# Batched equality masks with a two-slot row buffer, later waits for the layer-0 edge loads, and a reordered layer-1 node blend

A Trainium2 kernel in raw Bass, reviewed for correctness before it was run.

## The reference

~~~python
import numpy as np
import jax
import jax.numpy as jnp
def _softmax(x, axis=-1):
    return jax.nn.softmax(x, axis=axis)
def _gelu(x):
    return jax.nn.gelu(x, approximate=True)
def _silu(x):
    return jax.nn.silu(x)
def _sigmoid(x):
    return jax.nn.sigmoid(x)
def _layernorm(x, axis=-1, eps=1e-05):
    m = jnp.mean(x, axis=axis, keepdims=True)
    v = jnp.var(x, axis=axis, keepdims=True)
    return (x - m) / jnp.sqrt(v + eps)
def _scatter_add(tgt, idx, src, axis=0):
    return tgt.at[idx].add(src)
def _segment_sum(src, seg, n):
    return jax.ops.segment_sum(src, seg, n)
kernel_name = 'mk_gnn_preln_d2_gnn_r64_205209'
def setup_inputs(seed: int=0):
    np.random.seed(seed)
    _w = jnp.asarray
    def _rec_inputs():
        import jax
        import jax.numpy as jnp
        _gk = jax.random.key(seed)
        x = -0.0005121 + 1.001 * jax.random.normal(jax.random.fold_in(_gk, 1), (50000, 64), jnp.float32)
        src = jax.random.randint(jax.random.fold_in(_gk, 2), (25000,), 0, 50000, jnp.int32)
        dst = jnp.minimum((50000 * jax.random.uniform(jax.random.fold_in(_gk, 3), (25000,)) ** 2.0).astype(jnp.int32), 49999)
        _o = jnp.argsort(dst, stable=True)
        src = src[_o]
        dst = dst[_o]
        edge_attr_64 = -9.77346e-05 + 0.999888 * jax.random.normal(jax.random.fold_in(_gk, 12), (25000, 64), jnp.float32)
        edge_type_4 = jax.random.randint(jax.random.fold_in(_gk, 13), (25000,), 0, 4, jnp.int32)
        return (x, src, dst, edge_attr_64, edge_type_4)
    x, src, dst, edge_attr_64, edge_type_4 = _rec_inputs()
    def _L0_gnn_setup():
        import jax, jax.numpy as jnp
        import numpy as np
        N_NODES = 50000
        N_EDGES = 12500
        NDIM_IN = 64
        EDIMS = 64
        NDIM_OUT = 64
        key = jax.random.key(seed)
        ks = jax.random.split(key, 8)
        nfeats = jax.random.normal(ks[0], (N_NODES, NDIM_IN), dtype=jnp.float32)
        efeats = jax.random.normal(ks[1], (N_EDGES, EDIMS), dtype=jnp.float32)
        src = jax.random.randint(ks[2], (N_EDGES,), 0, N_NODES, dtype=jnp.int64 if jax.config.jax_enable_x64 else jnp.int32)
        dst = jax.random.randint(ks[3], (N_EDGES,), 0, N_NODES, dtype=jnp.int64 if jax.config.jax_enable_x64 else jnp.int32)
        scale_msg = 1.0 / np.sqrt(NDIM_IN + EDIMS)
        scale_app = 1.0 / np.sqrt(NDIM_IN + NDIM_OUT)
        W_msg_w = jax.random.normal(ks[4], (NDIM_OUT, NDIM_IN + EDIMS), dtype=jnp.float32) * scale_msg
        W_msg_b = jax.random.normal(ks[5], (NDIM_OUT,), dtype=jnp.float32) * scale_msg
        W_apply_w = jax.random.normal(ks[6], (NDIM_OUT, NDIM_IN + NDIM_OUT), dtype=jnp.float32) * scale_app
        W_apply_b = jax.random.normal(ks[7], (NDIM_OUT,), dtype=jnp.float32) * scale_app
        return {'nfeats': nfeats, 'efeats': efeats, 'src': src, 'dst': dst, 'W_msg_w': W_msg_w, 'W_msg_b': W_msg_b, 'W_apply_w': W_apply_w, 'W_apply_b': W_apply_b}
    _L0_gnn_all = _L0_gnn_setup()
    _L0_gnn_in = {k: v for k, v in _L0_gnn_all.items() if k in ('W_msg_w', 'W_msg_b', 'W_apply_w', 'W_apply_b')}
    del _L0_gnn_all
    def _L1_gnn_setup():
        import jax, jax.numpy as jnp
        import numpy as np
        N_NODES = 50000
        N_EDGES = 12500
        DIM = 64
        N_ETYPES = 4
        N_STEPS = 5
        def _gru_cell(a, h, w_ih, w_hh, b_ih, b_hh):
            gi = a @ w_ih.T + b_ih
            gh = h @ w_hh.T + b_hh
            i_r, i_z, i_n = jnp.split(gi, 3, axis=-1)
            h_r, h_z, h_n = jnp.split(gh, 3, axis=-1)
            r = jax.nn.sigmoid(i_r + h_r)
            z = jax.nn.sigmoid(i_z + h_z)
            n = jnp.tanh(i_n + r * h_n)
            return (1.0 - z) * n + z * h
        key = jax.random.key(seed)
        ks = jax.random.split(key, 10)
        feat = jax.random.normal(ks[0], (N_NODES, DIM), dtype=jnp.float32)
        src = jax.random.randint(ks[1], (N_EDGES,), 0, N_NODES, dtype=jnp.int32)
        dst = jax.random.randint(ks[2], (N_EDGES,), 0, N_NODES, dtype=jnp.int32)
        etypes = jax.random.randint(ks[3], (N_EDGES,), 0, N_ETYPES, dtype=jnp.int32)
        gain = float(np.sqrt(2.0))
        std = gain * float(np.sqrt(2.0 / (DIM + DIM)))
        W = jax.random.normal(ks[4], (N_ETYPES, DIM, DIM), dtype=jnp.float32) * std
        b = jnp.zeros((N_ETYPES, DIM), dtype=jnp.float32)
        bound = 1.0 / float(np.sqrt(DIM))
        w_ih = jax.random.uniform(ks[5], (3 * DIM, DIM), minval=-bound, maxval=bound, dtype=jnp.float32)
        w_hh = jax.random.uniform(ks[6], (3 * DIM, DIM), minval=-bound, maxval=bound, dtype=jnp.float32)
        b_ih = jax.random.uniform(ks[7], (3 * DIM,), minval=-bound, maxval=bound, dtype=jnp.float32)
        b_hh = jax.random.uniform(ks[8], (3 * DIM,), minval=-bound, maxval=bound, dtype=jnp.float32)
        return {'feat': feat, 'W': W, 'b': b, 'w_ih': w_ih, 'w_hh': w_hh, 'b_ih': b_ih, 'b_hh': b_hh, 'src': src, 'dst': dst, 'etypes': etypes}
    _L1_gnn_all = _L1_gnn_setup()
    _L1_gnn_in = {k: v for k, v in _L1_gnn_all.items() if k in ('W', 'b', 'w_ih', 'w_hh', 'b_ih', 'b_hh')}
    del _L1_gnn_all
    return {'x': x, 'src': src, 'dst': dst, 'edge_attr_64': edge_attr_64, 'edge_type_4': edge_type_4, 'L0_gnn_W_msg_w': _L0_gnn_in['W_msg_w'], 'L0_gnn_W_msg_b': _L0_gnn_in['W_msg_b'], 'L0_gnn_W_apply_w': _L0_gnn_in['W_apply_w'], 'L0_gnn_W_apply_b': _L0_gnn_in['W_apply_b'], 'L1_gnn_W': _L1_gnn_in['W'], 'L1_gnn_b': _L1_gnn_in['b'], 'L1_gnn_w_ih': _L1_gnn_in['w_ih'], 'L1_gnn_w_hh': _L1_gnn_in['w_hh'], 'L1_gnn_b_ih': _L1_gnn_in['b_ih'], 'L1_gnn_b_hh': _L1_gnn_in['b_hh']}
def reference(x, src, dst, edge_attr_64, edge_type_4, L0_gnn_W_msg_w, L0_gnn_W_msg_b, L0_gnn_W_apply_w, L0_gnn_W_apply_b, L1_gnn_W, L1_gnn_b, L1_gnn_w_ih, L1_gnn_w_hh, L1_gnn_b_ih, L1_gnn_b_hh):
    import jax
    import jax.numpy as jnp
    def _L0_gnn_ref(nfeats, efeats, src, dst, W_msg_w, W_msg_b, W_apply_w, W_apply_b):
        import jax, jax.numpy as jnp
        import numpy as np
        N_NODES = 50000
        N_EDGES = 12500
        NDIM_IN = 64
        EDIMS = 64
        NDIM_OUT = 64
        src_h = nfeats[src]
        msg_in = jnp.concatenate([src_h, efeats], axis=1)
        m = msg_in @ W_msg_w.T + W_msg_b
        agg = jax.ops.segment_sum(m, dst, num_segments=N_NODES)
        deg = jax.ops.segment_sum(jnp.ones((m.shape[0],), m.dtype), dst, num_segments=N_NODES)
        h_neigh = agg / jnp.maximum(deg, 1.0)[:, None]
        apply_in = jnp.concatenate([nfeats, h_neigh], axis=1)
        return jax.nn.relu(apply_in @ W_apply_w.T + W_apply_b)
    def _L1_gnn_ref(feat, W, b, w_ih, w_hh, b_ih, b_hh, src, dst, etypes):
        import jax, jax.numpy as jnp
        import numpy as np
        N_NODES = 50000
        N_EDGES = 12500
        DIM = 64
        N_ETYPES = 4
        N_STEPS = 5
        def _gru_cell(a, h, w_ih, w_hh, b_ih, b_hh):
            gi = a @ w_ih.T + b_ih
            gh = h @ w_hh.T + b_hh
            i_r, i_z, i_n = jnp.split(gi, 3, axis=-1)
            h_r, h_z, h_n = jnp.split(gh, 3, axis=-1)
            r = jax.nn.sigmoid(i_r + h_r)
            z = jax.nn.sigmoid(i_z + h_z)
            n = jnp.tanh(i_n + r * h_n)
            return (1.0 - z) * n + z * h
        n_nodes = feat.shape[0]
        h = feat
        for _ in range(N_STEPS):
            h_all = jnp.einsum('nd,ted->nte', h, W) + b
            m = h_all[src, etypes]
            a = jax.ops.segment_sum(m, dst, num_segments=n_nodes)
            h = _gru_cell(a, h, w_ih, w_hh, b_ih, b_hh)
        return h
    h = jnp.maximum(_layernorm(x, axis=-1), 0.0)
    x = x + _L0_gnn_ref(h, edge_attr_64, src, dst, L0_gnn_W_msg_w, L0_gnn_W_msg_b, L0_gnn_W_apply_w, L0_gnn_W_apply_b)
    h = jnp.maximum(_layernorm(x, axis=-1), 0.0)
    x = x + _L1_gnn_ref(h, L1_gnn_W, L1_gnn_b, L1_gnn_w_ih, L1_gnn_w_hh, L1_gnn_b_ih, L1_gnn_b_hh, src, dst, edge_type_4)
    return x
_drawn_inputs = setup_inputs
def setup_inputs(seed=0):
    import zlib
    import numpy as np
    out = dict(_drawn_inputs(seed))
    spreads = {'L1_gnn_b': (0.0, 0.1)}
    factors = {}
    for name, (base, spread) in spreads.items():
        noise = np.random.default_rng([zlib.crc32(name.encode()), seed]).standard_normal(out[name].shape)
        drawn = base * np.exp(spread * noise) if base else spread * noise
        out[name] = jnp.asarray(drawn.astype(out[name].dtype))
    for name, factor in factors.items():
        out[name] = (out[name] * factor).astype(out[name].dtype)
    return out
~~~

## The kernel before

This version passed the check below.

Parts that the change does not touch are left out, as marked.

~~~python
import concourse.bass as bass
from concourse import mybir
from contextlib import ExitStack
F32 = mybir.dt.float32
I32 = mybir.dt.int32
BF16 = mybir.dt.bfloat16
U8 = mybir.dt.uint8
ALU = mybir.AluOpType
ACT = mybir.ActivationFunctionType
AX = mybir.AxisListType
P = 128
N = 50000
E = 25000
D = 64
NT = 4
STEPS = 5
EPS = 1e-5
ET = -(-E // P)
Q = 4
NQ = ET // Q
R = 7
NR = NQ // R
BT = N // P
NB = P * BT
TAIL = N - NB
G = 6
NG = BT // G
H = 2 * Q
HL = BT - H * (NQ - 1)
X_RING = 5
ROWS = NB + P * ET
SKIP = 1000000
TAIL_P = E % P
def flat(ap):
    return ap.rearrange("p a b -> p (a b)")
def pipeline(eng, n, lags, back=2, tail=0):
    deep = max(lag for lag, _ in lags)
    for s in range(deep + back):
        for lag, body in lags:
            if s >= lag:
                body(s - lag)
    with eng.Fori(deep + back, n - tail) as s:
        for lag, body in lags:
            body(s - lag)
    for s in range(n - tail, n + deep):
# ... lines 46 to 48 left out
class Steps:
# ... lines 50 to 60 left out
    def end(self):
        assert self.done == self.per, (self.done, self.per)
    def wait(self, eng, it, k=None):
        if isinstance(it, int) and it < 0:
            return
        eng.wait_ge(self.sem, self.per * it + (self.per if k is None else k))
def program(nc, x, edge_attr, dst_col, dst_next, dst_row, prev_last, src_col, slot_node, type_col,
            wm_t, bm, wa_t, ba, wl_t, bl, wih_t, whh_t, bih, bhh, out):
    ctx = ExitStack()
    with ctx:
        def sb(name, shape, dt=F32):
            return ctx.enter_context(nc.sbuf_tensor(name, shape, dt))
        def sem(name):
            return ctx.enter_context(nc.semaphore(name))
        node_row = nc.dram_tensor("node_row", [N, 1], I32, kind="Internal").ap()
        h0_tab = nc.dram_tensor("h0_tab", [N, D], F32, kind="Internal").ap()
        x1_tab = nc.dram_tensor("x1_tab", [ROWS, D], F32, kind="Internal").ap()
        state = [nc.dram_tensor(f"state{k}", [ROWS, D], F32, kind="Internal").ap() for k in range(STEPS)]
# ... lines 79 to 156 left out
        ps = ctx.enter_context(nc.psum_tensor("ps", [P, 8, 512], F32))
# ... lines 158 to 199 left out
        s_held = sem("s_held")
        def hold(eng):
            eng.sem_inc(s_held, 1)
        def gates_a():
# ... lines 204 to 209 left out
        def _(sp):
# ... lines 211 to 235 left out
            load(brow_h[D:D + 1, 0:3 * D], row(bhh))
            load(b3f[:, 0, 0:2 * D], row(bih[0:2 * D]).to_broadcast([3, 2 * D]))
            load(b3f[:, 0, 3 * D:4 * D], row(bih[2 * D:3 * D]).to_broadcast([3, D]))
            load(b3f[:, 1, 0:3 * D], row(bhh).to_broadcast([3, 3 * D]))
            sp.wait_ge(s_setup, 20)
            sp.dma_start(node_row[0:NB, :].rearrange("(p t) a -> p (t a)", t=BT), node_ids[:, :]).then_inc(s_minit, 16)
# ... lines 242 to 246 left out
            W = G * D
# ... lines 248 to 253 left out
                sp.dma_start(h0_v[:, bass.ds(i * W, W)], flat(stage[:, :, :])).then_inc(b0_sth, 16)
            def b0_store_x1(i):
                b0_vc.wait(sp, i, 1)
                sp.dma_start(node_part(x1_tab)[:, bass.ds(i * W, W)], flat(x1b[:, :, :])).then_inc(b0_stx, 16)
            def b0_store_state(i):
                b0_vd.wait(sp, i)
                sp.dma_start(node_part(state[0])[:, bass.ds(i * W, W)], flat(hnew[:, 0:G, :])).then_inc(b0_sts, 16)
            def b0_arrived(s, n):
                if not isinstance(n, int) or n > 0:
                    sp.wait_ge(s, 16 * n)
                    hold(sp)
            pipeline(sp, NG, [(0, lambda i: b0_arrived(b0_ld, i)), (0, b0_load),
                              (2, lambda i: b0_arrived(b0_sth, i)), (2, b0_store_h0),
                              (4, lambda i: b0_arrived(b0_stx, i)), (4, b0_store_x1),
                              (5, lambda i: b0_arrived(b0_sts, i)), (5, b0_store_state)], back=7)
            C = R * Q * P
            def rows_in(r):
                if not isinstance(r, int) or r > 0:
                    sp.wait_ge(s_same, 2 * R * Q * r)
                sp.dma_start(drow[:, :], dst_row[:, bass.ds(r * C, C)].to_broadcast([P, C])).then_inc(s_drow, 16)
            rows_in(0)
            with sp.Fori(1, NR) as r:
                rows_in(r)
            V = Q * D
            def a0_load(i):
                a0_he.wait(sp, i - 4)
                sp.dma_start(nring[:, bass.ds((i % 4) * V, V)], edge_attr[:, bass.ds(i * V, V)]).then_inc(a0_ea, 16)
                sp.wait_ge(a0_ea, 16 * (i + 1))
                hold(sp)
            def a0_store_x1(i):
                a0_upd.wait(sp, i, 5)
                sp.dma_start(slot_part(x1_tab)[:, bass.ds(i * V, V)], flat(x1b[:, 0:Q, :])).then_inc(a0_stx, 16)
                sp.wait_ge(a0_stx, 16 * (i + 1))
                hold(sp)
            def a0_store(i):
                a0_vd.wait(sp, i)
                sp.dma_start(slot_part(state[0])[:, bass.ds(i * V, V)], h_slot[:, bass.ds(i * V, V)]).then_inc(a0_sts, 16)
                sp.wait_ge(a0_sts, 16 * (i + 1))
                hold(sp)
            sp.wait_ge(b0_sth, 16 * NG)
            b0_vd.wait(sp, NG - 1)
            pipeline(sp, NQ, [(0, a0_load), (3, a0_store_x1), (5, a0_store)], back=5)
            for k in range(STEPS):
                last = k == STEPS - 1
                src_t = node_part(state[k])
                dst_t = node_part(out if last else state[k + 1])
                if k == 0:
                    a0_he.wait(sp, NQ - 1)
                    sp.wait_ge(b0_sts, 16 * NG)
                    sp.wait_ge(b0_stx, 16 * NG)
                def cols(i):
                    w = (HL if isinstance(i, int) and i == NQ - 1 else H) * D
                    return bass.ds(i * H * D, w), w
                def b_load(i):
                    it = i + k * NQ
                    b_new.wait(sp, it - 4)
                    hold(sp)
                    c, w = cols(i)
                    sp.dma_start(nring[:, bass.ds((it % 4) * H * D, w)], src_t[:, c]).then_inc(b_ld, 16)
                    if last:
                        if not isinstance(i, int) or i >= 4:
                            sp.wait_ge(b_fin, i - 3)
                        sp.dma_start(xring_b[:, bass.ds((it % 4) * H * D, w)], node_part(x1_tab)[:, c]).then_inc(b_ld1, 16)
                        sp.wait_ge(b_ld1, 16 * (i + 1))
                    sp.wait_ge(b_ld, 16 * (it + 1))
                    hold(sp)
                def b_store(i):
                    it = i + k * NQ
                    if last:
                        sp.wait_ge(b_fin, i + 1)
                    else:
                        b_new.wait(sp, it)
                    c, w = cols(i)
                    sp.dma_start(dst_t[:, c], flat((fin if last else hnew)[:, :, :])[:, 0:w]).then_inc(b_st, 16)
                    sp.wait_ge(b_st, 16 * (it + 1))
                    hold(sp)
                def a_store(i):
                    it = i + k * NQ
# ... lines 332 to 334 left out
                    sp.wait_ge(a_st, 16 * (it + 1))
                    hold(sp)
                pipeline(sp, NQ, [(0, b_load), (2, b_store)] + ([] if last else [(4, a_store)]), back=6, tail=1)
            def f_load(i):
                if not isinstance(i, int):
                    sp.wait_ge(f_v, i - 3)
                sp.dma_start(nring[:, bass.ds((i % 4) * V, V)], slot_part(x1_tab)[:, bass.ds(i * V, V)]).then_inc(f_ld, 16)
# ... lines 342 to 347 left out
            for q in range(R):
                sp.wait_ge(f_sc[q], 16 * Q * NR)
        @block.gpsimd
        def _(pool):
# ... lines 352 to 381 left out
            T = R * Q
            pool.wait_ge(s_prep, 9)
            pool.wait_ge(s_minit, 32)
            def step(ins):
                ins.then_inc(s_pool, 1)
            with pool.Fori(0, NR) as r:
                step(pool.tensor_copy(idx_st[:, 0, :], own_idx[:, bass.ds(r * T, T)]))
                step(pool.tensor_copy(val_st[:, :], slot_row[:, bass.ds(r * T, T)]))
                pool.wait_ge(s_pool, 2 * r + 2)
                hold(pool)
                for t in range(T):
                    pool.indirect_dma_start(out=node_row[:, :],
                                            out_offset=bass.IndirectOffsetOnAxis(ap=idx_st[:, 0, t:t + 1], axis=0),
                                            in_=val_st[:, t:t + 1], in_offset=None,
                                            bounds_check=N - 1, oob_is_err=False).then_inc(s_mset, 16)
                pool.wait_ge(s_mset, 16 * T * (r + 1))
                hold(pool)
            with pool.Fori(0, NR) as r:
                step(pool.tensor_copy(idx_st[:, 0, :], src_i[:, bass.ds(r * T, T)]))
                pool.wait_ge(s_pool, 2 * NR + 2 * r + 1)
                hold(pool)
                for t in range(T):
                    pool.indirect_dma_start(out=val_st[:, t:t + 1], out_offset=None, in_=node_row[:, :],
                                            in_offset=bass.IndirectOffsetOnAxis(ap=idx_st[:, 0, t:t + 1], axis=0)
                                            ).then_inc(s_mget, 16)
                pool.wait_ge(s_mget, 16 * T * (r + 1))
                step(pool.tensor_copy(src_row[:, bass.ds(r * T, T)], val_st[:, :]))
                pool.wait_ge(s_pool, 2 * NR + 2 * r + 2)
                hold(pool)
            pool.dma_start(tail_now[TAIL_P:TAIL_P + TAIL, :], node_row[NB:N, :]).then_inc(s_tailnow, 16)
            pool.wait_ge(b0_sth, 16 * NG)
            pool.wait_ge(s_tail, 32)
            pool.wait_ge(s_same, 2 * ET)
            done = 4 * NR
            def a0_quad_in(r, q):
                i = r * R + q
                for j in range(Q):
                    t = q * Q + j
                    pool.indirect_dma_start(out=xring[:, t * D:(t + 1) * D], out_offset=None, in_=x[:, :],
                                            in_offset=bass.IndirectOffsetOnAxis(ap=idx_st[:, 0, t:t + 1], axis=0)
                                            ).then_inc(a0_g[q], 16)
                    pool.indirect_dma_start(out=ring[:, t * D:(t + 1) * D], out_offset=None, in_=h0_tab[:, :],
                                            in_offset=bass.IndirectOffsetOnAxis(ap=idx_st[:, 1, t:t + 1], axis=0)
                                            ).then_inc(a0_g[q], 16)
            def forward(sems, q, r, per, quad_sem):
                pool.wait_ge(sems[q], per * (r + 1))
                pool.sem_inc(quad_sem, 1)
            def a0_round(r):
                step(pool.tensor_copy(idx_st[:, 0, :], slot_i[:, bass.ds(r * T, T)]))
                step(pool.tensor_copy(idx_st[:, 1, :], src_i[:, bass.ds(r * T, T)]))
                pool.wait_ge(s_pool, done + 2 * r + 2)
                hold(pool)
                for q in range(R):
                    if not isinstance(r, int):
                        a0_upd.wait(pool, (r - 1) * R + q)
                        hold(pool)
                    a0_quad_in(r, q)
                    if q:
                        forward(a0_g, q - 1, r, 32 * Q, a0_quad)
                forward(a0_g, R - 1, r, 32 * Q, a0_quad)
            a0_round(0)
            with pool.Fori(1, NR) as r:
                a0_round(r)
            done += 2 * NR
            pool.wait_ge(b0_sts, 16 * NG)
            for k in range(STEPS):
                if k == 0:
                    pool.wait_ge(a0_sts, 16 * NQ)
                else:
                    pool.wait_ge(a_st, 16 * NQ * k)
                    pool.wait_ge(b_st, 16 * NQ * k)
# ... lines 453 to 489 left out
            for q in range(R):
                pool.wait_ge(f_sc[q], 16 * Q * NR)
        @block.scalar
        def _(act):
# ... lines 494 to 531 left out
            V = Q * D
            def a0_he_in(i):
# ... lines 534 to 536 left out
                a0_he.mark(copy(he[:, :, 0:D], tiles(ring[:, bass.ds((i % R) * V, V)], Q)))
                act.wait_ge(a0_ea, 16 * (i + 1))
                a0_he.mark(copy(he[:, :, D:2 * D], tiles(nring[:, bass.ds((i % 4) * V, V)], Q)))
                a0_he.end()
# ... lines 541 to 574 left out
            for k in range(STEPS):
# ... lines 576 to 588 left out
                def sigmoid_nodes(u):
                    def body(i):
                        b_gate.wait(act, at(i), u + 1)
                        if u == 0:
                            b_sig.begin(act, at(i))
                            b_new.wait(act, at(i) - 1)
                        b_sig.mark(nc.scalar.activation(rz_b[:, u * Q:(u + 1) * Q, :], gates_b()[:, :, 0:2 * D], ACT.Sigmoid))
                    return body
                def tanh_nodes(i):
                    b_pre.wait(act, at(i))
                    b_new.wait(act, at(i) - 1)
                    one(b_tanh, at(i), lambda: nc.scalar.activation(flat(cn_b), flat(pre_b), ACT.Tanh))
                def stage_src(i):
                    act.wait_ge(a_quad, at(i) + 1)
# ... lines 603 to 608 left out
                def type0(i):
                    a_mm.wait(act, at(i))
                    a_res.wait(act, at(i) - 1)
                    one(a_m0, at(i), lambda: copy(m[:, :, :], psf[:, 512:1536].rearrange("p (a t d) -> p a t d", t=NT, d=D)[:, :, 0, :]))
                def hi(i):
                    a_msg.wait(act, at(i))
                    a_agg.wait(act, at(i) - 1)
                    a_cut.begin(act, at(i))
                    a_cut.mark(copy(parts[:, 0, :, 0:D], m[:, :, :]))
                def mid(i):
                    a_res.wait(act, at(i), 1)
                    a_cut.mark(copy(parts[:, 1, :, 0:D], mres[:, :, :]))
                    a_cut.end()
                def stage_slots(i):
                    a_trh.wait(act, at(i) - 1)
                    one(a_stgh, at(i), lambda: copy(flat(stage2[:, :, :]), h_slot[:, bass.ds(i * V, V)]))
                def copy_slots(i):
                    a_trh.wait(act, at(i))
                    a_gate.wait(act, at(i) - 1)
                    one(a_evh, at(i), lambda: copy(stack[D:2 * D, :], ps[0:D, 0, :]))
                def sigmoid_slots(i):
                    a_gate.wait(act, at(i))
                    a_new.wait(act, at(i) - 1)
                    one(a_sig, at(i), lambda: nc.scalar.activation(rz[:, :, :], gates_a()[:, :, 0:2 * D], ACT.Sigmoid))
                def tanh_slots(i):
                    a_pre.wait(act, at(i))
                    one(a_tanh, at(i), lambda: nc.scalar.activation(flat(cn[:, :, :]), flat(pre[:, :, :]), ACT.Tanh))
                pipeline(act, NQ, [(2, hi), (2, stage_slots), (2, tanh_nodes), (2, mid), (3, sigmoid_slots),
                                   (2, copy_slots), (3, tanh_slots), (0, stage_nodes), (1, sigmoid_nodes(0)),
                                   (0, copy_nodes(0)), (0, stage_src), (1, type0), (0, copy_src),
                                   (1, sigmoid_nodes(1)), (0, copy_nodes(1))])
        @block.vector
        def _(dve):
            count = [0]
            def link(ins):
                count[0] += 1
                ins.then_inc(s_prep, 1)
                dve.wait_ge(s_prep, count[0])
            def ln_head(st, u, src, n, p=P):
                wide = lambda a: a.rearrange("p (n o) -> p n o", o=1).to_broadcast([p, n, D])
                st(nc.vector.tensor_reduce(ln_s[0:p, u, 0, 0:n], src, axis=AX.X, op=ALU.add))
                st(nc.vector.tensor_scalar(ln_s[0:p, u, 1, 0:n], ln_s[0:p, u, 0, 0:n], -1.0 / D, None, ALU.mult))
                st(nc.vector.tensor_tensor(ln_c[0:p, u, 0:n, :], src, wide(ln_s[0:p, u, 1, 0:n]), ALU.add))
                st(nc.vector.tensor_tensor(ln_q[0:p, u, 0:n, :], ln_c[0:p, u, 0:n, :], ln_c[0:p, u, 0:n, :], ALU.mult))
            def ln_sum(u, n, p=P):
                return nc.vector.tensor_reduce(ln_s[0:p, u, 2, 0:n], ln_q[0:p, u, 0:n, :], axis=AX.X, op=ALU.add)
            def ln_inv(u, n, p=P):
                return nc.vector.reciprocal(ln_s[0:p, u, 4, 0:n], ln_s[0:p, u, 3, 0:n])
            def ln_out(u, dst, n, p=P):
                wide = ln_s[0:p, u, 4, 0:n].rearrange("p (n o) -> p n o", o=1).to_broadcast([p, n, D])
                return nc.vector.scalar_tensor_tensor(dst, ln_c[0:p, u, 0:n, :], 0.0, wide, ALU.max, ALU.mult)
            dve.wait_ge(s_tail, 16)
            ln_head(link, 0, x1b[0:TAIL, 0:1, :], 1, TAIL)
# ... lines 662 to 665 left out
            dve.wait_ge(s_const, 16 * len(consts))
            link(nc.vector.tensor_tensor(last_f[:, :], dst_i[:, :], dstn_i[:, :], ALU.is_equal))
            link(nc.vector.scalar_tensor_tensor(own_idx[:, :], last_f[:, :], float(SKIP), dst_i[:, :], ALU.mult, ALU.add))
            link(nc.vector.tensor_copy(dst_f[:, :], dst_i[:, :]))
            link(nc.vector.tensor_copy(prev_f[:, :], prev_i[:, :]))
            for t in range(3):
                link(nc.vector.tensor_scalar(tmask[:, t, :], type_i[:, :], float(t + 1), None, ALU.is_equal))
            dve.wait_ge(s_setup, 24)
            link(nc.vector.tensor_tensor(wh[D:D + 1, :], brow_i[D:D + 1, 0:3 * D], brow_h[D:D + 1, 0:3 * D], ALU.add))
            link(nc.vector.tensor_tensor(b3acc[:, 0, :], b3f[:, 0, :], b3f[:, 1, :], ALU.add))
            link(nc.vector.tensor_copy(b3part[:, 0, :], b3acc[:, 0, :]))
            link(nc.vector.tensor_tensor(b3acc[:, 1, :], b3acc[:, 0, :], b3part[:, 0, :], ALU.subtract))
            link(nc.vector.tensor_copy(b3part[:, 1, :], b3acc[:, 1, :]))
            link(nc.vector.tensor_tensor(b3acc[:, 0, :], b3acc[:, 1, :], b3part[:, 1, :], ALU.subtract))
            link(nc.vector.tensor_scalar(b3acc[:, 1, :], b3part[:, 0, :], ident[0:3, 0:1], None, ALU.mult))
            link(nc.vector.scalar_tensor_tensor(b3acc[:, 1, :], b3part[:, 1, :], ident[0:3, 1:2], b3acc[:, 1, :], ALU.mult, ALU.add))
            link(nc.vector.scalar_tensor_tensor(bias3[0:3, :], b3acc[:, 0, :], ident[0:3, 2:3], b3acc[:, 1, :], ALU.mult, ALU.add))
            dve.wait_ge(s_tail, 32)
            W = G * D
# ... lines 685 to 689 left out
            def xs(i):
                return tiles(nring[:, bass.ds((i % X_RING) * W, W)], G)
            def stored(s, i):
                if not isinstance(i, int) or i > 0:
                    dve.wait_ge(s, 16 * i)
            def b0_sum1(i):
# ... lines 696 to 718 left out
                b0_vb.mark(ln_out(0, stage[:, :, :], G))
                b0_vb.end()
            def b0_centre1(i):
                b0_vd.wait(dve, i - 1)
                b0_sq1.wait(dve, i - 1)
                ln_centre(b0_vc, 1, x1b, G)
                b0_vc.end()
            def b0_centre0(i):
                b0_va.begin(dve, i)
                dve.wait_ge(b0_ld, 16 * (i + 1))
                b0_vb.wait(dve, i - 1)
                ln_centre(b0_va, 0, xs(i), G)
                b0_va.end()
            pipeline(dve, NG, [(4, b0_sum1), (1, b0_sum0), (3, b0_x1), (4, b0_out1), (1, b0_out0),
                               (3, b0_centre1), (0, b0_centre0)])
            T = R * Q
            with dve.Fori(0, NR) as r:
                dve.wait_ge(s_drow, 16 * (r + 1))
                hold(dve)
                with dve.Fori(0, T) as t:
                    g = r * T + t
                    nc.vector.tensor_scalar(same[:, bass.ds(g * P, P)], drow[:, bass.ds(t * P, P)],
                                            dst_f[:, bass.ds(g, 1)], None, ALU.is_equal).then_inc(s_same, 1)
                    nc.vector.tensor_scalar(cont[:, bass.ds(g * P, P)], drow[0:D + 1, bass.ds(t * P, P)],
                                            prev_f[:, bass.ds(g, 1)], None, ALU.is_equal).then_inc(s_same, 1)
            dve.wait_ge(s_same, 2 * ET)
            V = Q * D
            dve.wait_ge(b0_stx, 16 * NG)
            dve.wait_ge(b0_sts, 16 * NG)
            link(nc.vector.memset(aggT, 0.0))
            link(nc.vector.memset(stack[:, :], 0.0))
            def xq(i):
                return tiles(xring[:, bass.ds((i % R) * V, V)], Q)
            def a0_sum1(i):
                a0_vd.begin(dve, i)
                a0_sq1.wait(dve, i)
                a0_vd.mark(ln_sum(1, Q))
            def a0_sum0(i):
                a0_vb.begin(dve, i)
                a0_sq0.wait(dve, i)
                a0_vb.mark(ln_sum(0, Q))
            def a0_m(i):
                a0_msg.begin(dve, i)
                a0_p1.wait(dve, i)
                a0_cut.wait(dve, i - 1)
                bias = bm_all[:, :].rearrange("p (o d) -> p o d", o=1).to_broadcast([P, Q, D])
                a0_msg.link(nc.vector.tensor_tensor(m[:, :, :], tiles(ps[:, 2, 0:V], Q), bias, ALU.add))
            def a0_out1(i):
# ... lines 767 to 770 left out
            def a0_rest(i):
                a0_cut.wait(dve, i, 1)
                a0_msg.link(nc.vector.tensor_tensor(mres[:, :, :], m[:, :, :], parts[:, 0, :, 0:D], ALU.subtract))
            def a0_out0(i):
                a0_rt0.wait(dve, i)
# ... lines 776 to 779 left out
            def a0_low(i):
                a0_cut.wait(dve, i, 2)
                a0_msg.mark(nc.vector.tensor_tensor(parts[:, 2, :, 0:D], mres[:, :, :], parts[:, 1, :, 0:D], ALU.subtract))
                a0_msg.end()
            def a0_update(i):
                a0_upd.begin(dve, i)
                a0_p3.wait(dve, i)
                agg = ps[:, 5, 0:Q * (D + 1)].rearrange("p (a b) -> p a b", b=D + 1)
                a0_upd.link(nc.vector.tensor_scalar(rdeg[:, 0, :], agg[:, :, D], 1.0, None, ALU.max))
                a0_upd.link(nc.vector.reciprocal(rdeg[:, 1, :], rdeg[:, 0, :]))
                wide = rdeg[:, 1, :].rearrange("p (n o) -> p n o", o=1).to_broadcast([P, Q, D])
# ... lines 791 to 797 left out
            def a0_sums(i):
# ... lines 799 to 801 left out
                for j in range(Q):
                    before = (j + Q - 1) % Q * P + P - 1
                    c = slice(j * P, (j + 1) * P)
                    a0_sum.link(nc.vector.scalar_tensor_tensor(
                        aggT[0:D + 1, c], cont[:, bass.ds((i * Q + j) * P, P)], aggT[0:D + 1, before:before + 1],
                        ps[0:D + 1, 4, c], ALU.mult, ALU.add))
                a0_sum.end()
            def a0_centre0(i):
# ... lines 810 to 813 left out
                a0_va.end()
            pipeline(dve, NQ, [(1, a0_m), (4, a0_sum1), (1, a0_sum0), (1, a0_rest), (4, a0_out1), (1, a0_low),
                               (1, a0_out0), (3, a0_update), (2, a0_sums), (0, a0_centre0)])
            dve.wait_ge(s_tailnow, 16)
            link(nc.vector.tensor_tensor(tail_f[:, 0:1], tail_now[:, :], slot_row[:, ET - 1:ET], ALU.is_equal))
            link(nc.vector.tensor_scalar(tail_f[:, 1:2], cand[:, :], -float(SKIP), None, ALU.add))
            link(nc.vector.tensor_tensor(tail_f[:, 2:3], tail_f[:, 0:1], tail_f[:, 1:2], ALU.mult))
            link(nc.vector.tensor_scalar(tail_f[:, 3:4], tail_f[:, 2:3], float(SKIP), None, ALU.add))
            link(nc.vector.tensor_tensor(own_idx[:, ET - 1:ET], own_idx[:, ET - 1:ET], tail_f[:, 3:4], ALU.min))
            link(nc.vector.memset(hT_b[D:2 * D, :], 0.0))
            nc.vector.memset(hT_b[D:D + 1, :], 1.0).then_inc(s_ones, 1)
            for k in range(STEPS):
                last = k == STEPS - 1
                at = lambda i: i + k * NQ
                if k:
                    a_gate.wait(dve, k * NQ - 1)
                link(nc.vector.memset(stack[0:D, Q * P - 1:Q * P], 0.0))
                def rest(i):
                    a_res.begin(dve, at(i))
                    a_cut.wait(dve, at(i), 1)
                    a_res.link(nc.vector.tensor_tensor(mres[:, :, :], m[:, :, :], parts[:, 0, :, 0:D], ALU.subtract))
                def low(i):
                    a_cut.wait(dve, at(i), 2)
                    a_res.mark(nc.vector.tensor_tensor(parts[:, 2, :, 0:D], mres[:, :, :], parts[:, 1, :, 0:D], ALU.subtract))
                    a_res.end()
                def blend_nodes(i):
                    b_new.begin(dve, at(i))
                    h = tiles(nring[:, bass.ds((at(i) % 4) * H * D, H * D)], H)
                    b_tanh.wait(dve, at(i))
                    b_new.link(nc.vector.tensor_tensor(blend_b[:, :, :], h, cn_b, ALU.subtract))
                    b_new.link(nc.vector.tensor_tensor(blend_b[:, :, :], blend_b[:, :, :], rz_b[:, :, D:2 * D], ALU.mult))
                    stored(b_st, at(i))
                    b_new.mark(nc.vector.tensor_tensor(hnew[:, :, :], blend_b[:, :, :], cn_b, ALU.add))
                    b_new.end()
                    if last:
                        b_new.wait(dve, at(i))
                        dve.wait_ge(b_ld1, 16 * (i + 1))
                        x1 = tiles(xring_b[:, bass.ds((at(i) % 4) * H * D, H * D)], H)
                        nc.vector.tensor_tensor(fin[:, :, :], hnew[:, :, :], x1, ALU.add).then_inc(b_fin, 1)
                def pre_slots(i):
                    a_pre.begin(dve, at(i))
                    a_sig.wait(dve, at(i))
                    a_pre.link(nc.vector.tensor_tensor(pre[:, :, :], gates_a()[:, :, 2 * D:3 * D], rz[:, :, 0:D], ALU.mult))
                    a_pre.mark(nc.vector.tensor_tensor(pre[:, :, :], gates_a()[:, :, 3 * D:4 * D], pre[:, :, :], ALU.add))
                    a_pre.end()
                def run_sums(i):
                    a_sum.begin(dve, at(i))
                    a_agg.wait(dve, at(i))
                    a_gate.wait(dve, at(i) - 1)
                    for j in range(Q):
                        before = (j + Q - 1) % Q * P + P - 1
                        c = slice(j * P, (j + 1) * P)
                        a_sum.link(nc.vector.scalar_tensor_tensor(
                            stack[0:D, c], cont[0:D, bass.ds((i * Q + j) * P, P)], stack[0:D, before:before + 1],
                            ps[0:D, 3, c], ALU.mult, ALU.add))
                    a_sum.end()
                def blend_slots(i):
                    a_new.begin(dve, at(i))
                    h = tiles(h_slot[:, bass.ds(i * V, V)], Q)
                    a_tanh.wait(dve, at(i))
                    a_new.link(nc.vector.tensor_tensor(blend[:, :, :], h, cn[:, :, :], ALU.subtract))
                    a_new.link(nc.vector.tensor_tensor(blend[:, :, :], blend[:, :, :], rz[:, :, D:2 * D], ALU.mult))
                    a_new.mark(nc.vector.tensor_tensor(h, blend[:, :, :], cn[:, :, :], ALU.add))
                    a_new.end()
                def pre_nodes(u):
                    def body(i):
# ... lines 880 to 884 left out
                        b_pre.link(nc.vector.tensor_tensor(pre_b[:, half, :], gates_b()[:, :, 2 * D:3 * D],
                                                           rz_b[:, half, 0:D], ALU.mult))
                        b_pre.mark(nc.vector.tensor_tensor(pre_b[:, half, :], pre_b[:, half, :],
                                                           bin_all[:, :].rearrange("p (o d) -> p o d", o=1).to_broadcast([P, Q, D]), ALU.add))
                    return body
                def by_type(i):
                    a_msg.begin(dve, at(i))
                    a_msg.link(nc.vector.tensor_copy(tm_st[:, :, :], tmask[:, :, bass.ds(i * Q, Q)]))
                    a_m0.wait(dve, at(i))
                    all_t = psf[:, 512:1536].rearrange("p (a t d) -> p a t d", t=NT, d=D)
                    for t in range(1, NT):
                        hold(dve)
                        mask = tm_st[:, t - 1, :].rearrange("p (n o) -> p n o", o=1).to_broadcast([P, Q, D])
                        a_msg.link(nc.vector.copy_predicated(m[:, :, :], mask, all_t[:, :, t, :]))
                    a_msg.end()
                pipeline(dve, NQ, [(2, rest), (2, blend_nodes), (2, low), (3, pre_slots), (2, run_sums),
                                   (3, blend_slots), (1, pre_nodes(0)), (1, by_type), (1, pre_nodes(1))])
            def f_add(i, ring_free):
                dve.wait_ge(f_ld, 16 * (i + 1))
                slot = (i % R) * V
                nc.vector.tensor_tensor(ring[:, bass.ds(slot, V)], h_slot[:, bass.ds(i * V, V)],
                                        nring[:, bass.ds((i % 4) * V, V)], ALU.add).then_inc(f_v, 1)
            a_new.wait(dve, NQ * STEPS - 1)
            a_stg.wait(dve, NQ * STEPS - 1)
            for q in range(R):
                f_add(q, None)
            with dve.Fori(1, NR) as r:
                for q in range(R):
                    dve.wait_ge(f_sc[q], 16 * Q * r)
                    f_add(r * R + q, None)
        @block.tensor
        def _(pe):
# ... lines 917 to 919 left out
            def transposes(src, n, bank):
                hold(pe)
                for j in range(n):
                    b, c = (bank + j // 3, j % 3) if n == G else (bank, j)
                    last = nc.tensor.transpose(ps[0:D, b, c * P:(c + 1) * P], src[:, j, :], ident[:, :])
                return last
            def b0_transpose(i):
                b0_vb.wait(pe, i)
# ... lines 928 to 930 left out
            def b0_own(i):
# ... lines 932 to 936 left out
                b0_mm.mark(last)
            pipeline(pe, NG, [(3, b0_own), (2, b0_transpose)])
            def a0_0(i):
                a0_p0.begin(pe, i)
# ... lines 941 to 945 left out
            def a0_1(i):
# ... lines 947 to 951 left out
                a0_p1.mark(last)
            def sums(i, wide, bank):
                for j in range(Q):
                    for part in range(3):
                        last = nc.tensor.matmul(ps[0:wide, bank, j * P:(j + 1) * P], parts[:, part, j, 0:wide],
                                                same[:, bass.ds((i * Q + j) * P, P)], start=part == 0, stop=part == 2)
                return last
            def a0_2(i):
                a0_p2.begin(pe, i)
                a0_msg.wait(pe, i)
                a0_sum.wait(pe, i - 1)
                a0_p2.mark(sums(i, D + 1, 4))
                a0_vb.wait(pe, i)
                a0_evh.wait(pe, i - 1)
                a0_p2.mark(transposes(stage, Q, 1))
            def a0_3(i):
                a0_p3.begin(pe, i)
                a0_sum.wait(pe, i)
                a0_evh.wait(pe, i)
                a0_upd.wait(pe, i - 1, 4)
                for j in range(Q):
                    nc.tensor.matmul(ps[:, 5, j * (D + 1):(j + 1) * (D + 1)], aggT[:, j * P:(j + 1) * P], wa2[:, :], start=True, stop=True)
                for j in range(Q):
                    last = nc.tensor.matmul(ps[:, 6, j * D:(j + 1) * D], hT[:, j * P:(j + 1) * P], wa1[:, :], start=True, stop=True)
                a0_p3.mark(last)
            pe.wait_ge(s_same, 2 * ET)
            pipeline(pe, NQ, [(3, a0_3), (2, a0_2), (1, a0_1), (0, a0_0)])
            a0_vd.wait(pe, NQ - 1)
            pe.wait_ge(s_ones, 1)
            for k in range(STEPS):
                at = lambda i: i + k * NQ
                def one(steps, it, last):
                    steps.begin(pe, it)
                    steps.mark(last)
                def transpose_slots(i):
                    a_stgh.wait(pe, at(i))
                    if isinstance(i, int) and i == NQ - 1:
                        a_evh.wait(pe, at(i) - 1)
                    else:
                        b_ev.wait(pe, at(i) + 1)
                    one(a_trh, at(i), transposes(stage2, Q, 0))
                def transpose_nodes(u):
                    def body(i):
                        if u == 0:
                            b_stg.wait(pe, at(i))
                            a_evh.wait(pe, at(i) - 2)
                            if isinstance(i, int) and i == 1:
                                b_ev.wait(pe, at(0))
                            b_tr.begin(pe, at(i))
                        else:
                            a_ev.wait(pe, at(i))
                        b_tr.mark(transposes(stage_b[:, u * Q:(u + 1) * Q, :], Q, 0))
                    return body
                def transpose_src(i):
                    a_stg.wait(pe, at(i))
# ... lines 1007 to 1044 left out
def kernel(x, src, dst, edge_attr_64, edge_type_4, L0_gnn_W_msg_w, L0_gnn_W_msg_b, L0_gnn_W_apply_w,
# ... lines 1046 to 1080 left out
    args = [nc.dram_tensor(f"in_{name}", a.shape, mybir.dt.from_np(a.dtype), kind="ExternalInput").ap()
            for name, a in arrays.items()]
    out = nc.dram_tensor("out", [N, D], F32, kind="ExternalOutput").ap()
# ... lines 1084 to 1087 left out
~~~

## The change

The change shortens three stretches of the kernel. The `same` and `cont` masks are built by 28 wide `tensor_tensor` compares instead of 392 narrow `tensor_scalar` ones, fed from a `drow` buffer used as two halves so that a load overlaps a compare. In layer 0 the sync engine's wait for the edge-attribute loads moves next to the `x1` store, which goes from lag 3 to lag 4. In layer 1 the node blend is split and the scalar queue reordered, so that the vector engine has work while the scalar engine cuts the message into parts.

~~~diff
--- before.py
+++ after.py
@@ -26,8 +26,9 @@
 G = 6
 NG = BT // G
 H = 2 * Q
 HL = BT - H * (NQ - 1)
+CH = 2 * R
 X_RING = 5
 ROWS = NB + P * ET
 SKIP = 1000000
 TAIL_P = E % P
@@ -265,23 +266,27 @@
             pipeline(sp, NG, [(0, lambda i: b0_arrived(b0_ld, i)), (0, b0_load),
                               (2, lambda i: b0_arrived(b0_sth, i)), (2, b0_store_h0),
                               (4, lambda i: b0_arrived(b0_stx, i)), (4, b0_store_x1),
                               (5, lambda i: b0_arrived(b0_sts, i)), (5, b0_store_state)], back=7)
-            C = R * Q * P
+            C = CH * P
             def rows_in(r):
-                if not isinstance(r, int) or r > 0:
-                    sp.wait_ge(s_same, 2 * R * Q * r)
-                sp.dma_start(drow[:, :], dst_row[:, bass.ds(r * C, C)].to_broadcast([P, C])).then_inc(s_drow, 16)
-            rows_in(0)
-            with sp.Fori(1, NR) as r:
+                if not isinstance(r, int) or r > 1:
+                    sp.wait_ge(s_same, 2 * r - 2)
+                sp.dma_start(drow[:, bass.ds((r % 2) * C, C)], dst_row[:, bass.ds(r * C, C)].to_broadcast([P, C])
+                             ).then_inc(s_drow, 16)
+                sp.wait_ge(s_drow, 16 * (r + 1))
+                hold(sp)
+            for r in range(2):
+                rows_in(r)
+            with sp.Fori(2, ET // CH) as r:
                 rows_in(r)
             V = Q * D
             def a0_load(i):
                 a0_he.wait(sp, i - 4)
                 sp.dma_start(nring[:, bass.ds((i % 4) * V, V)], edge_attr[:, bass.ds(i * V, V)]).then_inc(a0_ea, 16)
-                sp.wait_ge(a0_ea, 16 * (i + 1))
+            def a0_store_x1(i):
+                sp.wait_ge(a0_ea, 16 * (i + 5)) if not isinstance(i, int) or i + 5 <= NQ else None
                 hold(sp)
-            def a0_store_x1(i):
                 a0_upd.wait(sp, i, 5)
                 sp.dma_start(slot_part(x1_tab)[:, bass.ds(i * V, V)], flat(x1b[:, 0:Q, :])).then_inc(a0_stx, 16)
                 sp.wait_ge(a0_stx, 16 * (i + 1))
                 hold(sp)
@@ -291,9 +296,9 @@
                 sp.wait_ge(a0_sts, 16 * (i + 1))
                 hold(sp)
             sp.wait_ge(b0_sth, 16 * NG)
             b0_vd.wait(sp, NG - 1)
-            pipeline(sp, NQ, [(0, a0_load), (3, a0_store_x1), (5, a0_store)], back=5)
+            pipeline(sp, NQ, [(0, a0_load), (4, a0_store_x1), (5, a0_store)], back=5)
             for k in range(STEPS):
                 last = k == STEPS - 1
                 src_t = node_part(state[k])
                 dst_t = node_part(out if last else state[k + 1])
@@ -410,9 +415,9 @@
                 hold(pool)
             pool.dma_start(tail_now[TAIL_P:TAIL_P + TAIL, :], node_row[NB:N, :]).then_inc(s_tailnow, 16)
             pool.wait_ge(b0_sth, 16 * NG)
             pool.wait_ge(s_tail, 32)
-            pool.wait_ge(s_same, 2 * ET)
+            pool.wait_ge(s_same, 2 * ET // CH)
             done = 4 * NR
             def a0_quad_in(r, q):
                 i = r * R + q
                 for j in range(Q):
@@ -632,9 +637,9 @@
                     one(a_sig, at(i), lambda: nc.scalar.activation(rz[:, :, :], gates_a()[:, :, 0:2 * D], ACT.Sigmoid))
                 def tanh_slots(i):
                     a_pre.wait(act, at(i))
                     one(a_tanh, at(i), lambda: nc.scalar.activation(flat(cn[:, :, :]), flat(pre[:, :, :]), ACT.Tanh))
-                pipeline(act, NQ, [(2, hi), (2, stage_slots), (2, tanh_nodes), (2, mid), (3, sigmoid_slots),
+                pipeline(act, NQ, [(2, hi), (2, tanh_nodes), (2, mid), (2, stage_slots), (3, sigmoid_slots),
                                    (2, copy_slots), (3, tanh_slots), (0, stage_nodes), (1, sigmoid_nodes(0)),
                                    (0, copy_nodes(0)), (0, stage_src), (1, type0), (0, copy_src),
                                    (1, sigmoid_nodes(1)), (0, copy_nodes(1))])
         @block.vector
@@ -730,19 +735,18 @@
                 ln_centre(b0_va, 0, xs(i), G)
                 b0_va.end()
             pipeline(dve, NG, [(4, b0_sum1), (1, b0_sum0), (3, b0_x1), (4, b0_out1), (1, b0_out0),
                                (3, b0_centre1), (0, b0_centre0)])
-            T = R * Q
-            with dve.Fori(0, NR) as r:
+            with dve.Fori(0, ET // CH) as r:
                 dve.wait_ge(s_drow, 16 * (r + 1))
-                hold(dve)
-                with dve.Fori(0, T) as t:
-                    g = r * T + t
-                    nc.vector.tensor_scalar(same[:, bass.ds(g * P, P)], drow[:, bass.ds(t * P, P)],
-                                            dst_f[:, bass.ds(g, 1)], None, ALU.is_equal).then_inc(s_same, 1)
-                    nc.vector.tensor_scalar(cont[:, bass.ds(g * P, P)], drow[0:D + 1, bass.ds(t * P, P)],
-                                            prev_f[:, bass.ds(g, 1)], None, ALU.is_equal).then_inc(s_same, 1)
-            dve.wait_ge(s_same, 2 * ET)
+                rows = drow[:, bass.ds((r % 2) * CH * P, CH * P)].rearrange("p (t e) -> p t e", e=P)
+                def wide(v, p):
+                    return v[:, bass.ds(r * CH, CH)].rearrange("p (t o) -> p t o", o=1).to_broadcast([p, CH, P])
+                def tile_block(v):
+                    return v[:, bass.ds(r * CH * P, CH * P)].rearrange("p (t e) -> p t e", e=P)
+                nc.vector.tensor_tensor(tile_block(same), rows, wide(dst_f, P), ALU.is_equal).then_inc(s_same, 1)
+                nc.vector.tensor_tensor(tile_block(cont), rows[0:D + 1], wide(prev_f, D + 1), ALU.is_equal).then_inc(s_same, 1)
+            dve.wait_ge(s_same, 2 * ET // CH)
             V = Q * D
             dve.wait_ge(b0_stx, 16 * NG)
             dve.wait_ge(b0_sts, 16 * NG)
             link(nc.vector.memset(aggT, 0.0))
@@ -839,9 +843,11 @@
                 def blend_nodes(i):
                     b_new.begin(dve, at(i))
                     h = tiles(nring[:, bass.ds((at(i) % 4) * H * D, H * D)], H)
                     b_tanh.wait(dve, at(i))
-                    b_new.link(nc.vector.tensor_tensor(blend_b[:, :, :], h, cn_b, ALU.subtract))
+                    b_new.mark(nc.vector.tensor_tensor(blend_b[:, :, :], h, cn_b, ALU.subtract))
+                def blend_nodes2(i):
+                    b_new.wait(dve, at(i), 1)
                     b_new.link(nc.vector.tensor_tensor(blend_b[:, :, :], blend_b[:, :, :], rz_b[:, :, D:2 * D], ALU.mult))
                     stored(b_st, at(i))
                     b_new.mark(nc.vector.tensor_tensor(hnew[:, :, :], blend_b[:, :, :], cn_b, ALU.add))
                     b_new.end()
@@ -896,9 +902,9 @@
                         hold(dve)
                         mask = tm_st[:, t - 1, :].rearrange("p (n o) -> p n o", o=1).to_broadcast([P, Q, D])
                         a_msg.link(nc.vector.copy_predicated(m[:, :, :], mask, all_t[:, :, t, :]))
                     a_msg.end()
-                pipeline(dve, NQ, [(2, rest), (2, blend_nodes), (2, low), (3, pre_slots), (2, run_sums),
+                pipeline(dve, NQ, [(2, rest), (2, blend_nodes), (2, low), (2, blend_nodes2), (3, pre_slots), (2, run_sums),
                                    (3, blend_slots), (1, pre_nodes(0)), (1, by_type), (1, pre_nodes(1))])
             def f_add(i, ring_free):
                 dve.wait_ge(f_ld, 16 * (i + 1))
                 slot = (i % R) * V
@@ -973,9 +979,9 @@
                     nc.tensor.matmul(ps[:, 5, j * (D + 1):(j + 1) * (D + 1)], aggT[:, j * P:(j + 1) * P], wa2[:, :], start=True, stop=True)
                 for j in range(Q):
                     last = nc.tensor.matmul(ps[:, 6, j * D:(j + 1) * D], hT[:, j * P:(j + 1) * P], wa1[:, :], start=True, stop=True)
                 a0_p3.mark(last)
-            pe.wait_ge(s_same, 2 * ET)
+            pe.wait_ge(s_same, 2 * ET // CH)
             pipeline(pe, NQ, [(3, a0_3), (2, a0_2), (1, a0_1), (0, a0_0)])
             a0_vd.wait(pe, NQ - 1)
             pe.wait_ge(s_ones, 1)
             for k in range(STEPS):
~~~

## The check

The check is the build for the chip, then a run in the instruction-level simulator with its race detector on. The run must end, and the outputs must be finite and agree with the reference within bounds. The ways it can end:

A. it passes
B. a data race: two accesses to the same memory (SBUF, PSUM or DRAM) that nothing orders, a PSUM bank conflict among them
C. a semaphore race: a wait that different increments can meet, or an increment or clear that is not ordered with a wait and can change what the wait sees
D. deadlock or hang: instructions wait on each other for ever, whether the build finds the cycle, the simulator stops, or the run times out
E. NaN or inf turns up in an output or on the way
F. wrong values: finite, but they differ from the reference by more than the check allows
G. a read of memory that was never written or still holds another tile's data, or an access out of bounds
H. the build refuses the kernel: no space, an operand or instruction that the hardware rules do not allow, or a check of the builder such as low-precision accumulation
I. the chip stops the program with an error

## The review, before the run

**Mask build: counts.** `CH` is 14, `ET` is 196, so `ET // CH` is 14 with no remainder. Two increments per trip give 28, and `2 * ET // CH` is 28 in the pool, vector and tensor waits. Waits on `s_same` in unseen lines cannot be checked.

**Mask build: buffer.** Two halves of 14*128 make 3584 columns, the width used before. `rows_in(r)` for r ≥ 2 waits for `2 * r - 2`, which is both compares of chunk r-2, the last readers of that half. Each load is followed by `sp.wait_ge(s_drow, 16 * (r + 1))`, so only one load at a time feeds `s_drow`. The vector wait on the same value is unambiguous.

**Mask build: operands.** `same`, `rows` and the broadcast column are all [128, 14, 128]. The `cont` form uses 65 partitions, as the old scalar form did. Values stay below 50000, exact in fp32. Dropping `hold(dve)` is harmless, since the wait precedes the first compare on an in-order queue.

**Layer-1 vector order.** `blend_nodes` marks step 1 of `b_new`. `blend_nodes2` waits for it with `b_new.wait(dve, at(i), 1)`, then marks two more; the total is unchanged. `nring` is released to `b_load` only by the complete `b_new`. `low` now precedes the rest of the blend and needs only `mid`, which needs only `rest`.

**Layer-1 scalar order.** `tanh_nodes` needs `b_pre(i)` and `b_new(i-1)`, both from the previous vector step. `mid` needs `rest(i)`, which needs `hi(i)`, still first. Neither needs `stage_slots(i)`, so no cycle appears.

**Layer-0 store at lag 4.** `a0_store_x1(i)` waits for `a0_upd` step 5. It runs after load i+4, which needs `a0_he(i)`, already upstream of that update. The extra lag closes no cycle. The wait is `16 * (i + 5)`, reaches 16*49 at s = 48 and is skipped for the four tail trips.

**Layer-0 edge loads: least trust.** The old `a0_load` ended with `sp.wait_ge(a0_ea, 16 * (i + 1))` and a `hold`, so one load at a time could raise `a0_ea`. That wait now lives in `a0_store_x1`, which first runs at s = 4.

- s = 0 to 3: only `a0_load` runs. `a0_he.wait(sp, i - 4)` returns at once for negative trips. Four DMAs are issued back to back, each with `.then_inc(a0_ea, 16)`, and nothing waits between them.
- s = 4: load 4 waits for `a0_he(0)`. Only afterwards does `a0_store_x1(0)` wait for `a0_ea` ≥ 80.
- s ≥ 5: each load is waited for before the next one, so the steady state is sound.

Meanwhile the scalar engine runs `act.wait_ge(a0_ea, 16 * (i + 1))` and copies `nring` slot i % 4 into `he`. For i = 0 it wants 16, while up to 64 increments are in flight from four unordered transfers. Increments of loads 1 to 3 can meet that wait before load 0 has landed. The waits for 32 and 48 have the same defect.

The Trainium skill's page "DMA: Bandwidth & Descriptors" says that completion on one issuing engine is not FIFO, and that two in-flight DMAs sharing a semaphore can satisfy a wait early. The slots differ, so no writes overlap; the fault is in what the wait proves. `a0_he(0)` rests on that same wait, so it cannot repair the order.

The visible load and store streams (`b0_arrived`, `b_load`, the new `rows_in`) keep one transfer in flight per semaphore. Waiting inside `a0_load` for i < 4, or giving each ring slot its own semaphore, would close the hole. The remaining doubt is whether the detector treats transfers of one queue as ordered.

Chances: A 0.19, B 0.07, C 0.66, D 0.03, E 0.00, F 0.01, G 0.01, H 0.03, I 0.00.

Forecast: C.

## The result

The version failed with a semaphore race.

~~~text
SemaphoreRace: Activation (I-4124) waits for semaphore $128 a0_ea >= 16, which can be met by SP (I-379) (incremented it to 16) and also by SP (I-382) (incremented it to 64): on hardware the wait may pass after either.
~~~

## The repair

A later version passed the same check. Against the failing version:

~~~diff
--- before.py
+++ after.py
@@ -275,23 +275,22 @@
                              ).then_inc(s_drow, 16)
                 sp.wait_ge(s_drow, 16 * (r + 1))
                 hold(sp)
             for r in range(2):
                 rows_in(r)
             with sp.Fori(2, ET // CH) as r:
                 rows_in(r)
             V = Q * D
             def a0_load(i):
+                b0_arrived(a0_ea, i)
                 a0_he.wait(sp, i - 4)
                 sp.dma_start(nring[:, bass.ds((i % 4) * V, V)], edge_attr[:, bass.ds(i * V, V)]).then_inc(a0_ea, 16)
             def a0_store_x1(i):
-                sp.wait_ge(a0_ea, 16 * (i + 5)) if not isinstance(i, int) or i + 5 <= NQ else None
-                hold(sp)
                 a0_upd.wait(sp, i, 5)
                 sp.dma_start(slot_part(x1_tab)[:, bass.ds(i * V, V)], flat(x1b[:, 0:Q, :])).then_inc(a0_stx, 16)
                 sp.wait_ge(a0_stx, 16 * (i + 1))
                 hold(sp)
             def a0_store(i):
                 a0_vd.wait(sp, i)
                 sp.dma_start(slot_part(state[0])[:, bass.ds(i * V, V)], h_slot[:, bass.ds(i * V, V)]).then_inc(a0_sts, 16)
                 sp.wait_ge(a0_sts, 16 * (i + 1))
                 hold(sp)
~~~

## Which parts matter

Each of these was run through the same check:

- only the part of the repair at lines 284 to 284 (from `a0_he.wait(sp, i - 4)`) of the failing version: passed the check
- only the part of the repair at lines 287 to 288 (from `sp.wait_ge(a0_ea, 16 * (i + 5)) if not isinstance(i, int) or i + 5 <= `) of the failing version: failed with a semaphore race, as before

## Why

**The fault.** The change took the wait out of `a0_load` and put it in `a0_store_x1`, which was also moved from lag 3 to lag 4:

`sp.wait_ge(a0_ea, 16 * (i + 5)) if not isinstance(i, int) or i + 5 <= NQ else None`

The lag-4 stage first runs at s = 4, so nothing on the sync engine looks at `a0_ea` during the first four trips.

**Counting the trips.** With `back=5` and a deepest lag of 5, trips 0 to 9 are plain Python.

- At s = 0 to 3 only `a0_load` runs. `a0_he.wait(sp, i - 4)` gets -4 to -1 and returns without emitting a wait.
- Each of these trips therefore emits just its DMA with `.then_inc(a0_ea, 16)`. Four transfers are issued one after another on one semaphore.
- At s = 4, load 4 first waits for `a0_he(0)`. Only then comes the moved wait, for 16 * 5 = 80.

The scalar engine executes `act.wait_ge(a0_ea, 16 * (i + 1))`, which is ≥ 16 for i = 0. It means "load 0 has landed". Up to 64 increments from four unordered loads can be arriving, so any of the loads can meet it.

The message says this: the wait for `a0_ea >= 16` can be met by I-379, which brought the count to 16, and by I-382, which brought it to 64. The numbers 379 to 382 span four instructions, which fits loads 0 to 3 issued back to back.

The moved wait cannot help. It sits behind `a0_he(0)`, and the scalar engine completes that only after passing the ambiguous wait. In the old version each load was followed by `sp.wait_ge(a0_ea, 16 * (i + 1))`, so only one was ever outstanding.

**What cures it.** The inserted line is `b0_arrived(a0_ea, i)`. For i > 0 it waits for `16 * i` and calls `hold(sp)`. Load i is not issued until loads 0 to i-1 have landed, so only load i can raise the count from 16i to 16(i + 1).

This is a real ordering on the engine that issues the loads, so it removes the cause and does more than satisfy the detector. Load i can still be in flight during the stores of its own trip, so some overlap remains possible.

**What does not matter to the race.** The runs of parts decide this. The insertion alone, with the moved wait kept, passed. Deleting the moved wait and its `hold` alone failed as before.

With the insertion in place that wait proves nothing further that the loads need, and it stalls the sync engine on the load issued in the same trip. The last load is still covered before `nring` is used again, by the unchanged `a0_he.wait(sp, NQ - 1)` ahead of layer 1.

The lag of 4, the mask build, the blend split and the scalar reordering all stand in the version that passed.

**Not settled.** No run separates the wait inside `b0_arrived` from its `hold(sp)`. Only one pair of increments was reported, so other waits on `a0_ea` are judged by arithmetic alone. No timing is shown.

## On a chip

Yes, it could do harm. The Trainium skill's page "DMA: Bandwidth & Descriptors" says that completion is not FIFO per issuing engine, and that two transfers in flight on one semaphore were seen on trn2 to let a wait pass while part of a buffer was stale. Here, by the code, the scalar engine could copy old `nring` bytes into `he` and silently corrupt the layer-0 messages; no chip run is shown.

## The review in hindsight

The forecast was right in both letter and place. The deciding step was counting the prologue: `a0_he.wait` returns at once for negative trips, the new wait first runs at s = 4, and so four loads share `a0_ea` against a wait for 16. The review also saw that `a0_he(0)` rests on the same wait and cannot repair the order.

One real omission: it names the waits for 32 and 48 as sharing the defect and stops there. Load 4 needs only `a0_he(0)`, so it can be in flight together with load 3. Then 48 from loads 0 to 2, 15 from load 3 and 1 from load 4 make 64, so the wait for 64 was exposed too.

Its stated doubt, whether the detector treats transfers of one queue as ordered, is answered by the message for the increments of these loads on `a0_ea`: both increments it names come from SP. Of its proposed cures, waiting inside `a0_load` for i < 4 follows the same principle as the repair, but was not run.

## What to carry to other kernels

When a completion wait moves from the stage that issues a DMA to a stage with a larger lag, count the prologue trips: until the later stage first runs, the issued transfers can share the semaphore with no wait between them. A wait for 16 * (i + 1) identifies transfer i only if transfer i+1 cannot be issued before it lands. One way to keep some overlap is to wait for the previous transfer just before issuing the next, as the repair does; the skill's advice is one semaphore per in-flight slot.
